# A change to a kernel

A Trainium2 kernel in raw Bass. Each change is traced through the code before it is run; then its result is given, and at the end why.

## The inputs

The reference program's inputs, by name, type and shape:

~~~text
x: float32 [50000, 128]
src: int32 [25000]
dst: int32 [25000]
edge_attr_128: float32 [25000, 128]
L0_gnn_u: float32 [64, 128]
L0_gnn_W0: float32 [128, 384]
L0_gnn_b0: float32 [128]
L0_gnn_W1: float32 [128, 128]
L0_gnn_b1: float32 [128]
L0_gnn_W2: float32 [128, 128]
L0_gnn_b2: float32 [128]
L0_gnn_g0: float32 [128]
L0_gnn_bt0: float32 [128]
L0_gnn_g1: float32 [128]
L0_gnn_bt1: float32 [128]
L0_gnn_g2: float32 [128]
L0_gnn_bt2: float32 [128]
~~~

## The kernel

This version passes the check below. Parts that the changes do not touch are left out, as marked.

~~~python
import math
import concourse.bass as bass
from concourse import mybir
from contextlib import ExitStack
def gnn_resnorm_kernel(nc, x, src, edge_attr, u, W0, b0, W1, b1, W2, b2, g0, bt0, g1, bt1, g2, bt2, table, out):
    fp32, bf16, fp16, i32 = mybir.dt.float32, mybir.dt.bfloat16, mybir.dt.float16, mybir.dt.int32
    ALU = mybir.AluOpType
    ACT = mybir.ActivationFunctionType
    AX = mybir.AxisListType.X
    N, D = x.shape
    E = edge_attr.shape[0]
    P = 128
    BI = 8
    BN = P * BI
    NBF = N // BN
    PL = (N - NBF * BN) // BI
    NB = NBF + 1
    NT = NB * BI
    HT = 4
    HC = HT * P
    NH = 2 * NB
    NHF = 2 * NBF
    ETF = E // P
    EPL = E - ETF * P
    NE = ETF + 1
    EBF = NE // BI
    EB = EBF + 1
    RW = D + 1
    SLOTS = P * NT
    ZT = 14
    ZP = 112
    ZB = (0,) + tuple(range(8, P // 2 + 1, 4))
    NZ = 2 * (len(ZB) - 1)
    EPS = 1e-5
    BEHIND = 7
    PART = 76
    BANKS = 8
    PER = 4
    RING = 4
    FAR = 4.0e7
    RG = NT // HT
    XBANK = (0, 3)
    XLAG = 3
    LEVEL = [min(P // 2, 4 * math.ceil((m + 5.5 * math.sqrt(m) + 3) / 4)) for m in ((b + 1) * BN / 2 / NT for b in range(EB))]
    PIECE = [LEVEL[b] // 4 - 2 for b in range(EB)]
    XH = 2 * EBF
    assert N % BI == 0 and NHF % BANKS == 0 and 0 < PL < P and 0 < EPL < P and HT * P == 512
    assert NE - EBF * BI == HT and EBF % RING == 0 and XH == NBF and NBF % PER == 0 and FAR > E * NT + SLOTS
    assert all((b - a) * NT % (ZP * ZT) == 0 for a, b in zip(ZB, ZB[1:]))
    x_full = x[0:NBF * BN, :].rearrange("(g p s i) f -> p s g (i f)", p=P, s=2, i=HT)
    x_last = x[NBF * BN:N, :].rearrange("(p s i) f -> p s (i f)", s=2, i=HT)
    o_full = out[0:NBF * BN, :].rearrange("(g p s i) f -> p s g (i f)", p=P, s=2, i=HT)
    o_last = out[NBF * BN:N, :].rearrange("(p s i) f -> p s (i f)", s=2, i=HT)
    e_full = edge_attr[0:ETF * P, :].rearrange("(p t) f -> p (t f)", p=P)
    e_last = edge_attr[ETF * P:E, :]
    src_full = src[0:ETF * P].rearrange("(p t) -> p t", p=P)
    src_last = src[ETF * P:E].rearrange("(p t) -> p t", t=1)
    tab = table[0:SLOTS, :].rearrange("(p j) c -> p (j c)", p=P)
    ctx = ExitStack()
    with ctx:
        def sb(name, shape, dt=fp32, where=ctx):
            return where.enter_context(nc.sbuf_tensor(name, shape, dt))
        def sem(name):
            return ctx.enter_context(nc.semaphore(name))
        ident = sb("ident", [P, P])
        lo1_row = sb("lo1_row", [P, P])
        W0aT = sb("W0aT", [P, P])
        vecs = sb("vecs", [P, 10])
        ones3 = sb("ones3", [3, P], bf16)
        stats = sb("stats", [P, NH, 6])
        agg = sb("agg", [P, 2])
        eps = sb("eps", [P, 1])
# ... lines 73 to 77 left out
        ovf = sb("ovf", [P, 1], i32)
        xr = sb("xr", [P, 4, HC])
        tabr = sb("tabr", [P, PER, HT * RW])
        stage = sb("stage", [P, 2, HC])
        oneh = sb("oneh", [P, 2, HC])
        h_last = tabr[:, 2:4, :].rearrange("p a c -> p (a c)")[:, 0:BI * PL]
        W1T, W2T = oneh[:, 0, 0:P], oneh[:, 0, P:2 * P]
        W1S, W2S = oneh[:, 0, 2 * P:3 * P], oneh[:, 0, 3 * P:4 * P]
        lnst = oneh[:, 1, 0:4 * HT * 6].rearrange("p (a i c) -> p a i c", a=2, i=2 * HT)
        lnm = oneh[:, 1, P:P + 4 * 5 * 2 * HT].rearrange("p (a k i) -> p a k i", a=4, k=5)
        ps = ctx.enter_context(nc.psum_tensor("ps", [P, 8, 512], fp32))
        sa = ExitStack()
        with sa:
# ... lines 91 to 100 left out
            before = sb("before", [P, P], bf16, sa)
# ... lines 102 to 114 left out
            most = sb("most", [P, EB * BI], fp32, sa)
            late = sb("late", [P, NE], fp32, sa)
            anylate = sb("anylate", [P, 1], bf16, sa)
            posI = sb("posI", [P, NE], i32, sa)
            zero = sb("zero", [ZP, ZT * RW], fp32, sa)
            wraw = sb("wraw", [P, 3, P], fp32, sa)
            vraw = sb("vraw", [10, P], fp32, sa)
            W0bT = sb("W0bT", [P, P], fp32, sa)
            W0cT = sb("W0cT", [P, P], fp32, sa)
            rcnt = sb("rcnt", [P, NT], fp32, sa)
            rsplit = sb("rsplit", [RG, 3, HC], bf16, sa)
            rleft = sb("rleft", [RG, HC], fp32, sa)
            xT_b = sb("xT_b", [P, HC], fp32, sa)
            tmax = sb("tmax", [P, 1], fp32, sa)
            f_e = sb("f_e", [P, D], fp32, sa)
# ... lines 130 to 134 left out
            f_kb = sb("f_kb", [P, P], fp32, sa)
            f_same = sb("f_same", [P, P], fp32, sa)
            f_earlier = sb("f_earlier", [P, P], fp32, sa)
            f_junk = sb("f_junk", [P, P], fp32, sa)
            f_old = sb("f_old", [P, RW], fp32, sa)
            f_new = sb("f_new", [P, RW], fp32, sa)
        h = sb("h", [P, NHF * HC])
        xT_places = (stage[:, 1, :], xT_b[:])
        rrow = xr[:, 2, :].bitcast(bf16).rearrange("p (a c) -> p a c", a=2)
        zbuf = xr[:, 3, :]
        r_rows = nc.dram_tensor("r_rows", (3, NT * P), bf16, kind="Internal").ap()
        w_in, v_in, src_in = sem("w_in"), sem("v_in"), sem("src_in")
        zero_done = [sem(f"zero_done{c}") for c in range(len(ZB) - 1)]
        scat_done = [sem(f"scat_done{i}") for i in range(RING)]
        e_in = [sem(f"e_in{i}") for i in range(4)]
        px_in = [sem(f"px_in{i}") for i in range(4)]
        px_T, px_Tc, px_M, px_Mc, lo1_ok = sem("px_T"), sem("px_Tc"), sem("px_M"), sem("px_Mc"), sem("lo1_ok")
        r_in = [sem("r_in0"), sem("r_in1")]
        rT_done, rsplit_ok, r_out, rb_done = sem("rT_done"), sem("rsplit_ok"), sem("r_out"), sem("rb_done")
        z_out, add_done, hx_ready, hp_ready = sem("z_out"), sem("add_done"), sem("hx_ready"), sem("hp_ready")
        x_in = [sem(f"x_in{i}") for i in range(4)]
        x2_in = [sem(f"x2_in{i}") for i in range(4)]
        tab_in = [sem(f"tab_in{i}") for i in range(4)]
        w12_in, w12T_done, w12_ok = sem("w12_in"), sem("w12T_done"), sem("w12_ok")
        out_w = [sem(f"out_w{i}") for i in range(4)]
        iota_ok, zero_ok, tri_ok, ident_ok, srcset = (
            sem("iota_ok"), sem("zero_ok"), sem("tri_ok"), sem("ident_ok"), sem("srcset"))
        wT_done, wT_ready, v_done, v_ready, b0_done, bias_ok = (
            sem("wT_done"), sem("wT_ready"), sem("v_done"), sem("v_ready"), sem("b0_done"), sem("bias_ok"))
        oh_ready, tri_done, rank_ready, cmp_done, pos_ready = (
            sem("oh_ready"), sem("tri_done"), sem("rank_ready"), sem("cmp_done"), sem("pos_ready"))
        eT_done, eT_ready, pj_done, rows_ready = sem("eT_done"), sem("eT_ready"), sem("pj_done"), sem("rows_ready")
        dve_s, ovf_ok, rcnt_ok = sem("dve_s"), sem("ovf_ok"), sem("rcnt_ok")
        posf_ok, late_ok, late_sum, dump_ok = sem("posf_ok"), sem("late_ok"), sem("late_sum"), sem("dump_ok")
        turn = sem("turn")
        act_turn = sem("act_turn")
        xT_done, xT_ready, mx_done, oh0_ready, mz_done, st0 = (
            sem("xT_done"), sem("xT_ready"), sem("mx_done"), sem("oh0_ready"), sem("mz_done"), sem("st0"))
        f_zero, f_in, f_got, f_done = sem("f_zero"), sem("f_in"), sem("f_got"), sem("f_done")
        f_T, f_Tc, f_P, f_Pc, f_keys, f_row, f_idx, f_C, f_sum, fch = (
            sem("f_T"), sem("f_Tc"), sem("f_P"), sem("f_Pc"), sem("f_keys"), sem("f_row"), sem("f_idx"), sem("f_C"),
            sem("f_sum"), sem("fch"))
        f_sameok = sem("f_sameok")
# ... lines 178 to 185 left out
        part_ok, wsc_ok = sem("part_ok"), sem("wsc_ok")
        y_ready, sum_done, res_ready, lnst_ok, lnv_ok, lnsd_ok, lnr_ok = (
            sem("y_ready"), sem("sum_done"), sem("res_ready"), sem("lnst_ok"), sem("lnv_ok"), sem("lnsd_ok"),
            sem("lnr_ok"))
        def wait(eng, s, n):
            if not (isinstance(n, int) and n <= 0):
                eng.wait_ge(s, n)
        def np_(q):
            return PL if isinstance(q, int) and q >= NHF else P
        def hcol(q):
            if isinstance(q, int) and q >= NHF:
                return h_last[:, (q - NHF) * HT * PL:(q - NHF + 1) * HT * PL]
            return h[:, bass.ds(q * HC, HC)] if not isinstance(q, int) else h[:, q * HC:(q + 1) * HC]
        def half_of(t, s):
            if isinstance(t, int):
                return t if t >= NHF else t // 2 + t % 2 * NBF
            return (t - s % 2) // 2 + s % 2 * NBF
        def has_x(t, s):
            return s % 2 == 0 or (isinstance(t, int) and t >= NHF)
        def xnum(t):
            return NBF + t - NHF if isinstance(t, int) and t >= NHF else t // 2
        def xtile(n):
            return n * 2 if not isinstance(n, int) or n <= NBF else NHF + n - NBF
        def split_index(t, s):
            return (t - s % 2) // 2
        def z_free(eng, t, s):
            if not (isinstance(t, int) and t < PER):
                eng.wait_ge(z_out if s % 2 else hx_ready, split_index(t - PER, s) + 1)
        def zcol(q):
            if isinstance(q, int):
                return xr[:, q, :] if q < PER else h[:, (q - PER) * HC:(q - PER + 1) * HC]
            return h[:, bass.ds((q - PER) * HC, HC)]
        def halves(eng, step, peel=1, per=PER):
            for q in range(peel * per):
                step(q, q % per)
            with eng.Fori(peel, NHF // per - 1) as it:
                for s in range(per):
                    step(it * per + s, s)
            for q in range(NHF - per, NH):
                step(q, q % per)
        def halves_in_two(eng, step, cut, between, peel=1):
            for q in range(peel * PER):
                step(q, q % PER)
            for a, b in ((peel, cut // PER), (cut // PER, NHF // PER - 1)):
                with eng.Fori(a, b) as it:
                    for s in range(PER):
                        step(it * PER + s, s)
                if b == cut // PER:
                    between()
            for q in range(NHF - PER, NH):
                step(q, q % PER)
        def dve_adds(s):
            return s % PER == 3
        def pair(q, s):
            return (q - s % 2) // 2
        def applied(eng, q):
            q, odd = q
            if not (isinstance(q, int) and q < 0):
                eng.wait_ge(lnv_ready if odd else lna_ready, (q - odd) // 2 + 1)
        def blocks(eng, step, peel=1):
            for b in range(peel * RING):
                step(b, b % RING)
            with eng.Fori(peel, EBF // RING) as it:
                for r_ in range(RING):
                    step(it * RING + r_, r_)
            step(EBF, EBF % RING)
        def last_block(b):
            return isinstance(b, int) and b == EBF
        def first_block(b):
            return isinstance(b, int) and b == 0
        def tiles_of(b):
            return HT if last_block(b) else BI
        def parts_of(b):
            return range(1) if last_block(b) else range(2)
        def tp(t):
            return EPL if isinstance(t, int) and t == ETF else P
        def scattered(r_):
            return 16 * (BI * len(range(r_, EBF, RING)) + (HT if r_ == EBF % RING else 0))
        def clear(eng, c, done):
            for a, b in ((ZB[c], ZB[c + 1]), (P - ZB[c + 1], P - ZB[c])):
                v = table[a * NT:b * NT, :].rearrange("(p k j) c -> p k (j c)", p=ZP, j=ZT)
                eng.dma_start(v, zero[:].unsqueeze(1).to_broadcast([ZP, (b - a) * NT // (ZP * ZT), ZT * RW])).then_inc(done, 16)
        def rebuild(eng, step):
            eng.wait_ge(ovf_ok, 1)
            full = eng.value_load(ovf[0:1, 0:1], min_val=0, max_val=1)
            with eng.If(full):
                with eng.Fori(0, ETF) as t:
                    step(t, P)
                step(ETF, EPL)
                eng.wait_ge(f_done, 16 * NE)
        block = ctx.enter_context(nc.Block())
        @block.sync
        def _(sp):
            sp.dma_start(srcI[:, 0:ETF], src_full).then_inc(src_in, 16)
            sp.wait_ge(srcset, 1)
            sp.dma_start(srcI[0:EPL, ETF:NE], src_last).then_inc(src_in, 16)
            sp.dma_start(wraw[:, 0:3, :].rearrange("p a b -> p (a b)"), W0).then_inc(w_in, 16)
            def load_edges(b, r):
                wait(sp, eT_done, 2 * (b - 3))
                if last_block(b):
                    sp.dma_start(er[:, r, 0:(HT - 1) * D], e_full[:, b * BN:b * BN + (HT - 1) * D]).then_inc(e_in[r], 16)
                    sp.dma_start(er[0:EPL, r, (HT - 1) * D:HT * D], e_last).then_inc(e_in[r], 16)
                else:
                    cols = (slice(b * BN, (b + 1) * BN) if isinstance(b, int) else bass.ds(b * BN, BN))
                    sp.dma_start(er[:, r, :], e_full[:, cols]).then_inc(e_in[r], 16)
            def load_px(i, s):
                wait(sp, px_T, i - 3)
                if isinstance(i, int):
                    sp.dma_start(xr[:, s, :], x_full[:, 1, i, :]).then_inc(px_in[s], 16)
                else:
                    sp.dma_start(xr[:, s, :], x_full[:, 1, bass.ds(i, 1), :]).then_inc(px_in[s], 16)
            def pieces(a, z):
                for c in range(a + 1, z + 1):
                    clear(sp, c, zero_done[c])
# ... lines 300 to 313 left out
            def feed(b, r_):
                i = 2 * (b - XLAG) + 4
                with_x = not (isinstance(b, int) and b < XLAG)
                if isinstance(b, int) and b + 3 < EB:
                    pieces(PIECE[b + 2], PIECE[b + 3])
                if with_x:
                    load_px(i, (2 * (r_ - XLAG) + 4) % PER)
                if not (isinstance(b, int) and b + RING >= EB):
                    load_edges(b + RING, r_)
                if with_x:
                    load_px(i + 1, (2 * (r_ - XLAG) + 5) % PER)
# ... lines 325 to 328 left out
            def load_x(n, s, free):
                wait(sp, xT_done, free)
                if isinstance(n, int) and n >= NBF:
                    sp.dma_start(xr[0:PL, s, :], x_last[:, n - NBF, :]).then_inc(x_in[s], 16)
                else:
                    g = slice(n, n + 1) if isinstance(n, int) else bass.ds(n, 1)
                    sp.dma_start(xr[:, s, :], x_full[:, 0, g, :]).then_inc(x_in[s], 16)
            def load_table(t, s):
                wait(sp, mz_done, t - 3)
                n = HT * RW
                cols = slice(t * n, (t + 1) * n) if isinstance(t, int) else bass.ds(t * n, n)
                sp.dma_start(tabr[:, s, :], tab[:, cols]).then_inc(tab_in[s], 16)
            def load_r(t, s):
                wait(sp, rb_done, t - 1)
                cols = slice(t * HC, (t + 1) * HC) if isinstance(t, int) else bass.ds(t * HC, HC)
                sp.dma_start(rrow[0:3, s % 2, :], r_rows[:, cols]).then_inc(r_in[s % 2], 16)
            sp.wait_ge(px_T, XH)
            load_x(0, 0, 0)
            load_x(1, 1, 0)
            sp.wait_ge(rsplit_ok, 1)
            for k in range(3):
                sp.dma_start(r_rows[k, :].rearrange("(a p l) -> p a l", a=HT, p=RG),
                             rsplit[:, k, :].rearrange("p (a l) -> p a l", a=HT)).then_inc(r_out, 16)
            for r_ in range(RING):
                sp.wait_ge(scat_done[r_], scattered(r_))
            def fetch(t, p):
                wait(sp, f_done, 16 * t)
                v = e_last if isinstance(t, int) else e_full[:, bass.ds(t * D, D)]
                sp.dma_start(f_e[0:p, :], v).then_inc(f_in, 16)
            rebuild(sp, fetch)
            sp.wait_ge(px_Mc, XH)
            sp.wait_ge(r_out, 48)
            load_table(0, 0)
# ... lines 362 to 368 left out
            def more(t, s):
                if not (isinstance(t, int) and t + PER >= NH):
                    load_r(t + PER, s)
                if not (isinstance(t, int) and t + PER >= NH):
                    load_table(t + PER, s)
                if s % 2 == 0 and not (isinstance(t, int) and t // 2 + 3 >= NBF + 2):
                    load_x(split_index(t, s) + 3, 1 - s // 2, split_index(t, s) + 2)
            for t in range(PER):
                more(t, t)
            with sp.Fori(1, NHF // PER - 2) as it:
                for s in range(PER):
                    more(it * PER + s, s)
            for t in range(NHF - 2 * PER, NH):
                more(t, t % PER)
            sp.wait_ge(mz_done, NHF + 1)
            sp.dma_start(tabr[:, 0, 0:P], W1).then_inc(w12_in, 16)
            sp.dma_start(tabr[:, 0, P:2 * P], W2).then_inc(w12_in, 16)
            def rows_of(full, last, q, k):
                if isinstance(q, int):
                    return last[:, q % 2, :] if q >= NHF else full[:, q // NBF, q % NBF, :]
                return full[:, k, bass.ds(q - k * NBF, 1), :]
            def load_x2(q, s, k=None):
                if not dve_adds(s):
                    wait(sp, sum_done, q - 3)
                elif not (isinstance(q, int) and q < PER):
                    sp.wait_ge(res_ready, (q - 3) // PER)
                sp.dma_start(zcol(q)[0:np_(q), :], rows_of(x_full, x_last, q, k)).then_inc(x2_in[s], 16)
            def store(q, s, k=None):
                applied(sp, (q, s % 2))
                sp.dma_start(rows_of(o_full, o_last, q, k), zcol(q)[0:np_(q), :]).then_inc(out_w[s], 16)
            sp.wait_ge(mz_done, NH)
            sp.wait_ge(add_done, NBF)
            for q in range(PER):
                load_x2(q, q)
            def move(q, s, k=None):
                if not (isinstance(q, int) and q + PER >= NH):
                    load_x2(q + PER, s, k)
                if not (isinstance(q, int) and q < BEHIND):
                    store(q - BEHIND, (s - BEHIND) % PER, k)
            for k in range(2):
                for q in range(k * NBF, k * NBF + 3 * PER):
                    move(q, q % PER)
                with sp.Fori(k * NBF // PER + 3, (k + 1) * NBF // PER - 1) as it:
                    for s in range(PER):
                        move(it * PER + s, s, k)
                for q in range((k + 1) * NBF - PER, (k + 1) * NBF):
                    move(q, q % PER)
            for q in range(NHF, NH + BEHIND):
                if q < NH:
                    move(q, q % PER)
                else:
                    store(q - BEHIND, (q - BEHIND) % PER)
            for s in range(PER):
                sp.wait_ge(out_w[s], 16 * len(range(s, NH, PER)))
        @block.gpsimd
        def _(pool):
            nc.gpsimd.memset(srcI[:, ETF:NE], 0).then_inc(srcset, 1)
            nc.gpsimd.iota(iot[:], [[1, NT]], base=0, channel_multiplier=0).then_inc(iota_ok, 1)
            nc.gpsimd.iota(pidx_i[:], [[0, 1]], base=0, channel_multiplier=1).then_inc(iota_ok, 1)
            nc.gpsimd.iota(dump_i[:], [[P, NE]], base=SLOTS, channel_multiplier=1).then_inc(dump_ok, 1)
            for b in range(EB):
                last = nc.gpsimd.memset(most[:, b * BI:(b + 1) * BI], LEVEL[b] - 0.5)
            last.then_inc(dump_ok, 1)
            for b in range(EB):
                for i in range(tiles_of(b)):
                    t = b * BI + i
                    if i == 0 and b == 0:
                        pool.wait_ge(zero_done[0], 32)
                    elif i == (HT if b == 0 else 0):
                        for c in range(PIECE[b - 1] + 1 if b else 1, PIECE[b] + 1):
                            pool.wait_ge(zero_done[c], 32)
                    if b == 0 and i % HT == 0:
                        pool.wait_ge(pos_ready, i // HT + 1)
                    elif i == 0:
                        pool.wait_ge(pos_ready, b + 2)
                    if i % HT == 0:
                        pool.wait_ge(rows_ready, t // HT + 1)
                    pool.indirect_dma_start(
                        out=table[:, :], out_offset=bass.IndirectOffsetOnAxis(ap=posI[0:tp(t), t:t + 1], axis=0),
                        in_=rows[0:tp(t), b % RING, i, :], in_offset=None).then_inc(scat_done[b % RING], 16)
            def gather_scatter(t, p):
                pool.wait_ge(f_zero, 16 * NZ)
                wait(pool, f_done, 16 * t)
                pool.wait_ge(f_idx, t + 1)
                pool.sem_inc(turn, 1)
                pool.indirect_dma_start(out=f_old[0:p, :], out_offset=None, in_=table[0:SLOTS, :],
                                        in_offset=bass.IndirectOffsetOnAxis(ap=f_get[0:p, 0:1], axis=0)).then_inc(f_got, 16)
                pool.wait_ge(f_sum, t + 1)
                pool.sem_inc(turn, 1)
                pool.indirect_dma_start(out=table[:, :], out_offset=bass.IndirectOffsetOnAxis(ap=f_put[0:p, 0:1], axis=0),
                                        in_=f_new[0:p, :], in_offset=None).then_inc(f_done, 16)
# ... lines 460 to 466 left out
            def add0(t, s):
                pool.wait_ge(z_out, split_index(t, s) + 1)
                pool.sem_inc(turn, 1)
                v = hcol(half_of(t, s))
                nc.gpsimd.tensor_tensor(v, v, zbuf, ALU.add).then_inc(add_done, 1)
            pool.wait_ge(px_Mc, XH)
            halves(pool, lambda t, s: None if has_x(t, s) else add0(t, s))
            def moments(k, r, last):
# ... lines 475 to 495 left out
            def shift(k, r, last):
                pn = PL if last else P
                pool.wait_ge(lnrs_ok, k + 1)
                pool.sem_inc(turn, 1)
                nc.gpsimd.tensor_tensor(lnm[0:pn, r, 4, :], lnm[0:pn, r, 0, :], lnm[0:pn, r, 3, :], ALU.mult).then_inc(lnr_ok, 1)
            def pairs(k, r):
                if not (isinstance(k, int) and k == 0):
                    shift(k - 1, (r - 1) % 4, False)
                moments(k, r, isinstance(k, int) and k == NBF)
# ... lines 505 to 512 left out
        def _(act):
# ... lines 514 to 517 left out
            def e_T(b, k):
                hf, n = 2 * b + k, (HT - 1) * P + tp(b * BI + HT - 1 if last_block(b) else b)
                act.wait_ge(eT_done, hf + 1)
                wait(act, pj_done, hf)
                nc.scalar.activation(stage[:, 0, 0:n], ps[:, 3, 0:n], ACT.Copy).then_inc(eT_ready, 1)
            def e_P(b, r_, k):
                hf = 2 * b + k
                if k == 0:
                    if not (isinstance(b, int) and b < RING):
                        act.wait_ge(scat_done[r_], 16 * BI * (b // RING) if isinstance(b, int) else (16 * BI // RING) * (b - r_))
                    n = tiles_of(b)
                    lo1 = lo1F[:, b * BI:b * BI + n] if isinstance(b, int) else lo1F[:, bass.ds(b * BI, BI)]
# ... lines 530 to 537 left out
            def x_T(i, s):
                act.wait_ge(px_T, i + 1)
                wait(act, px_M, i - 1)
                nc.scalar.activation(xT_places[s], ps[:, 4 + 3 * s, :], ACT.Copy).then_inc(px_Tc, 1)
            def x_P(i):
                act.wait_ge(px_M, i + 1)
                nc.scalar.activation(hcol(i + NBF), ps[:, 6, :], ACT.Copy).then_inc(px_Mc, 1)
            def block_copies(b, r_):
                past = lambda k: not (isinstance(b, int) and b < k)
# ... lines 547 to 572 left out
            def copies(t, p):
                act.wait_ge(f_T, t + 1)
                nc.scalar.activation(f_eT[:, 0:p], ps[:, 3, 0:p], ACT.Copy).then_inc(f_Tc, 1)
                act.wait_ge(f_P, t + 1)
                nc.scalar.activation(f_p[0:p, :], ps[0:p, 5, 0:D], ACT.Copy).then_inc(f_Pc, 1)
            rebuild(act, copies)
            def copy_xT(n, s, free):
                act.wait_ge(xT_done, n + 1)
                wait(act, mx_done, free)
                w = HT * np_(xtile(n))
                nc.scalar.activation(stage[:, s, 0:w], ps[:, XBANK[s], 0:w], ACT.Copy).then_inc(xT_ready, 1)
            def relu_x(t, s):
                act.wait_ge(mz_done, t + 1)
                w = HT * np_(t)
                nc.scalar.activation(hcol(half_of(t, s)), ps[:, 4 + s, 0:w], ACT.Relu, bias=bias[:, 0:1]).then_inc(hx_ready, 1)
            def take_z(t, s):
                act.wait_ge(mz_done, t + 1)
                if not (isinstance(t, int) and t < 2):
                    act.wait_ge(add_done, split_index(t - 2, s) + 1)
                nc.scalar.activation(zbuf, ps[:, 4 + s, :], ACT.Copy).then_inc(z_out, 1)
            def relu_p(t, s):
                act.wait_ge(add_done, split_index(t, s) + 1)
                if not isinstance(t, int):
                    act.sem_inc(act_turn, 1)
                v = hcol(half_of(t, s))
                nc.scalar.activation(v, v, ACT.Relu, bias=bias[:, 0:1]).then_inc(hp_ready, 1)
# ... lines 599 to 602 left out
            def layer0(t, s):
                some = lambda k: not (isinstance(t, int) and (t < k or t - k >= NH))
                if s % 2:
                    if not (isinstance(t, int) and t > NHF):
                        copy_xT((t + 3) // 2, (s + 3) // 2 % 2, (t + 1) // 2)
                    if some(1):
                        relu_x(t - 1, s - 1)
                else:
                    if some(1) and not (isinstance(t, int) and t > NHF):
                        take_z(t - 1, (s - 1) % PER)
                    if some(3):
                        relu_p(t - 3, (s - 3) % PER)
# ... lines 615 to 617 left out
            def bn_sqrt(l):
                act.wait_ge(agg_ok, l + 1)
                nc.scalar.activation(bn_std[:], bn_t[:], ACT.Sqrt).then_inc(std_ok, 1)
# ... lines 621 to 623 left out
                def layer(q, s):
                    act.wait_ge(mm[l], q + 1)
                    pn = np_(q)
                    nc.scalar.activation(hcol(q), ps[:, s, 0:HT * pn], ACT.Relu, bias=bias[:, l:l + 1]).then_inc(hr[l], 1)
# ... lines 628 to 631 left out
            def normalise(q, s):
                wait(act, sum_done, q - 1)
                pn = np_(q)
                nc.scalar.activation(stage[:, s % 2, 0:HT * pn], hcol(q), ACT.Identity,
                                     bias=bn_c[:, 2:3], scale=bn_a[:, 2:3]).then_inc(y_ready, 1)
            def ln_sqrt(q, s):
                act.wait_ge(lnv_ok, pair(q, s) + 1)
                pn, r = np_(q), s // 2
                nc.scalar.activation(lnm[0:pn, r, 2, :], lnm[0:pn, r, 1, :], ACT.Sqrt, bias=eps[0:pn, 0:1],
                                     scale=1.0 / D).then_inc(lnsd_ok, 1)
            def ln_apply(q, s):
                act.wait_ge(lnr_ok, pair(q, s) + 1)
                pn, r = np_(q), s // 2
                for j in range(HT):
                    c, i = slice(j * D, (j + 1) * D), s % 2 * HT + j
                    last = nc.scalar.activation(zcol(q)[0:pn, c], ps[0:pn, s, c], ACT.Identity,
                                                bias=lnm[0:pn, r, 4, i:i + 1], scale=lnm[0:pn, r, 3, i:i + 1])
                last.then_inc(lna_ready, 1)
            normalise(0, 0)
            def final(q, s):
                some = lambda k: not (isinstance(q, int) and (q < k or q - k >= NH))
                if s % 2 and some(5):
                    ln_sqrt(q - 5, (s - 5) % BANKS)
                if some(-1):
                    normalise(q + 1, (s + 1) % BANKS)
                if s % 2 == 0 and some(6):
                    ln_apply(q - 6, (s - 6) % BANKS)
# ... lines 659 to 662 left out
        def _(dve):
            chain = [0]
            def link(ins):
                chain[0] += 1
                ins.then_inc(dve_s, 1)
                dve.wait_ge(dve_s, chain[0])
# ... lines 669 to 684 left out
            def onehot(t, i):
                wait(dve, cmp_done, t - 3)
                r, p = i % 4, tp(t)
                sc = (lambda a: a[0:p, t:t + 1]) if isinstance(t, int) else (lambda a: a[:, bass.ds(t, 1)])
                nc.vector.tensor_scalar(ohh[0:p, r, :], hi_row[0:p, :], sc(hiF), None, ALU.is_equal)
                nc.vector.tensor_scalar(ohl[0:p, r, :], lo_row[0:p, :], sc(loF), None, ALU.is_equal).then_inc(oh_ready, 1)
            def select(t, i, r_):
                p = tp(t)
                dve.wait_ge(tri_done, t + 1)
                nc.vector.tensor_tensor_reduce(out=junk[0:p, i % 2, :], in0=ohh[0:p, i % 4, :], in1=ps[0:p, i % 2, 0:NT],
                                               scale=1.0, scalar=0.0, op0=ALU.mult, op1=ALU.add,
                                               accum_out=rank[0:p, r_ % 2, i:i + 1]).then_inc(rank_ready, 1)
            def slots(b, r_, k, i0=0, i1=BI, before_it=None):
                own = slice(i0, i1)
                cols = slice(b * BI + i0, b * BI + i1) if isinstance(b, int) else bass.ds(b * BI, BI)
# ... lines 700 to 702 left out
                if k == 0:
                    dve.wait_ge(rank_ready, b * BI + i1)
                    nc.vector.tensor_tensor(late[:, cols], got, most[:, cols], ALU.is_gt).then_inc(posf_ok, 1)
                    nc.vector.scalar_tensor_tensor(out=even(posf[:, own]), in0=even(got), scalar=float(NT),
# ... lines 707 to 740 left out
            slots(EBF - 1, (EBF - 1) % RING, 2)
            dve.wait_ge(pos_ready, EBF + 1)
            for k in range(3):
                slots(EBF, EBF % RING, k, 0, HT)
            link(nc.vector.tensor_reduce(tmax[:], late[:], axis=AX, op=ALU.max))
            nc.vector.tensor_copy(anylate[:], tmax[:]).then_inc(late_ok, 1)
            dve.wait_ge(cmp_done, NE)
            dve.wait_ge(late_sum, 1)
            nc.vector.tensor_scalar(ovf[:], ps[:, 3, 0:1], 0.5, None, ALU.is_gt).then_inc(ovf_ok, 1)
# ... lines 750 to 757 left out
            def merge(t, p):
                col = (lambda a: a[0:p, t:t + 1]) if isinstance(t, int) else (lambda a: a[:, bass.ds(t, 1)])
                def then(ins, k):
                    ins.then_inc(fch, 1)
                    dve.wait_ge(fch, t * 6 + k)
                wait(dve, f_done, 16 * t)
                key = f_key[0:p, 0:1]
                then(nc.vector.tensor_scalar(key, col(loF), float(NT), None, ALU.mult), 1)
# ... lines 766 to 781 left out
            def onehots(t, s):
                dve.wait_ge(tab_in[s], 16 * (t // PER + 1) if isinstance(t, int) else 4 * (t - s) + 16)
                dve.wait_ge(rb_done, t + 1)
                wait(dve, mz_done, t - 1)
                pn = np_(t)
                for j in range(HT):
                    c = slice(j * P, j * P + pn)
                    last = nc.vector.scalar_tensor_tensor(
                        out=oneh[:, s % 2, c], in0=lo1_row[:, 0:pn], scalar=tabr[:, s, j * RW + D:(j + 1) * RW],
                        in1=ps[:, 1 + s % 2, c], op0=ALU.is_equal, op1=ALU.mult)
                last.then_inc(oh0_ready, 1)
            def stat(l, q, i, ready, n=None):
                dve.wait_ge(ready, i + 1 if n is None else n)
                dst = stats[:, i, :] if isinstance(i, int) else stats[:, bass.ds(i, 1), :].rearrange("p a c -> p (a c)")
                nc.vector.bn_stats(dst, hcol(q)).then_inc(stl[l], 1)
            def gather_first(l, issued=PART):
                both = stats[:, PART - 1, :].rearrange("p (a c) -> p c a", a=2)
                dve.wait_ge(stl[l], issued)
                link(nc.vector.bn_aggr(agg[:], stats[:, 0:PART, :].rearrange("p a c -> p (a c)")))
                nc.vector.memset(both[:, 0, :], PART * HC / 2.0)
                nc.vector.tensor_copy(both[:, 1, :], agg[:, 0:1].to_broadcast([P, 2]))
                nc.vector.tensor_scalar(both[:, 2, :], agg[:, 1:2].to_broadcast([P, 2]), PART * HC / 2.0, None,
                                        ALU.mult).then_inc(part_ok, 1)
            def stat0(t, s):
                x_done = has_x(t, s)
                n = xnum(t) + 1 if x_done else split_index(t, s) + 1
                stat(0, half_of(t, s), t, hx_ready if x_done else hp_ready, n)
            def layer0(t, s):
                some = lambda k: not (isinstance(t, int) and (t < k or t - k >= NH))
                if some(-1):
                    onehots(t + 1, (s + 1) % PER)
                if s % 2 and some(3):
                    stat0(t - 3, (s - 3) % PER)
                if s % 2 == 0 and some(5):
                    stat0(t - 5, (s - 5) % PER)
            dve.wait_ge(px_Mc, XH)
            onehots(0, 0)
            L0_CUT = PART + 8
            halves_in_two(dve, layer0, L0_CUT, lambda: gather_first(0, L0_CUT - 4), peel=2)
            layer0(NH, NH % PER)
            stat0(NHF - 1, (NHF - 1) % PER)
            stat0(NHF, NHF % PER)
            stat0(NH - 1, (NH - 1) % PER)
            def batchnorm(l, W=None, WS=None):
                dve.wait_ge(stl[l], NH)
                dve.wait_ge(part_ok, l + 1)
                link(nc.vector.bn_aggr(agg[:], stats[:, PART - 1:NH, :].rearrange("p a c -> p (a c)")))
                nc.vector.tensor_scalar(bn_t[:], agg[:, 1:2], EPS, None, ALU.add).then_inc(agg_ok, 1)
                dve.wait_ge(std_ok, l + 1)
                link(nc.vector.reciprocal(bn_std[:], bn_std[:]))
                link(nc.vector.tensor_tensor(bn_a[:, l:l + 1], bn_std[:], vecs[:, 4 + 2 * l:5 + 2 * l], ALU.mult))
                if W is not None:
                    nc.vector.tensor_scalar(WS, W, bn_a[:, l:l + 1], None, ALU.mult).then_inc(wsc_ok, 1)
                link(nc.vector.tensor_tensor(bn_t[:], agg[:, 0:1], bn_a[:, l:l + 1], ALU.mult))
                nc.vector.tensor_tensor(bn_c[:, l:l + 1], vecs[:, 5 + 2 * l:6 + 2 * l], bn_t[:], ALU.subtract).then_inc(ac_ok, 1)
            dve.wait_ge(w12T_done, 1)
            nc.vector.tensor_copy(oneh[:, 0, 0:2 * P], ps[:, 0, 0:2 * P]).then_inc(w12_ok, 1)
            dve.wait_ge(w12_ok, 1)
            for l, W, WS in ((1, W1T, W1S), (2, W2T, W2S)):
                batchnorm(l - 1, W, WS)
                dve.wait_ge(bmm_ok, l)
                nc.vector.tensor_tensor(bias[:, l:l + 1], ps[:, 7, 0:1], vecs[:, 1 + l:2 + l], ALU.add).then_inc(fold_ok, 1)
                halves_in_two(dve, lambda q, s: stat(l, q, q, hr[l]), PART, lambda: gather_first(l))
            batchnorm(2)
            def residual(q, s):
                dve.wait_ge(sum_done, q + 1)
                dve.wait_ge(x2_in[s % PER], 16 * (q // PER + 1) if isinstance(q, int) else 4 * (q - s % PER) + 16)
                z = zcol(q)[0:np_(q), :]
                nc.vector.tensor_tensor(z, ps[0:np_(q), s, :], z, ALU.add).then_inc(res_ready, 1)
            def stats_may(q, s):
                if dve_adds(s):
                    dve.wait_ge(res_ready, (q - 3) // PER + 1)
                else:
                    dve.wait_ge(sum_done, q + 1)
                wait(dve, lnm1_ok, pair(q - 2, s))
            def ln_stats(q, s):
                pn = np_(q)
                z = zcol(q) if dve_adds(s) else ps[:, s, :]
                for j in range(HT):
                    last = nc.vector.bn_stats(lnst[0:pn, s // 2 % 2, s % 2 * HT + j, :], z[0:pn, j * D:(j + 1) * D])
                last.then_inc(lnst_ok, 1)
            def rstd(q, s):
                dve.wait_ge(lnsd_ok, pair(q, s) + 1)
                pn, r = np_(q), s // 2
                nc.vector.reciprocal(lnm[0:pn, r, 3, :], lnm[0:pn, r, 2, :]).then_inc(lnrs_ok, 1)
            def ln_apply(q, s):
                dve.wait_ge(lnr_ok, pair(q, s) + 1)
                pn, r = np_(q), s // 2
                for j in range(HT):
                    c, i = slice(j * D, (j + 1) * D), s % 2 * HT + j
                    v = zcol(q)[0:pn, c]
                    last = nc.vector.tensor_scalar(v, v if dve_adds(s) else ps[0:pn, s, c], lnm[0:pn, r, 3, i:i + 1], lnm[0:pn, r, 4, i:i + 1], ALU.mult, ALU.add)
                last.then_inc(lnv_ready, 1)
            def final(q, s):
                some = lambda k: not (isinstance(q, int) and (q < k or q - k >= NH))
                if dve_adds(s) and some(0):
                    residual(q, s)
                if some(0):
                    stats_may(q, s)
                if s % 2 and some(4):
                    ln_apply(q - 4, (s - 4) % BANKS)
                if s % 2 == 0 and some(4):
                    rstd(q - 4, (s - 4) % BANKS)
                if some(0):
                    ln_stats(q, s)
            halves(dve, final, per=BANKS)
            for q in range(NH, NH + 4):
                final(q, q % BANKS)
        @block.tensor
        def _(pe):
            def setup_w():
                pe.wait_ge(ident_ok, 1)
                pe.wait_ge(w_in, 16)
                for k in range(3):
                    last = nc.tensor.transpose(ps[:, 4, k * P:(k + 1) * P], wraw[:, k, :], ident[:])
                last.then_inc(wT_done, 1)
                pe.wait_ge(wT_ready, 1)
            def setup_v():
                pe.wait_ge(v_in, 160)
                pe.wait_ge(px_Tc, XH)
                nc.tensor.transpose(ps[:, 7, 0:10], vraw[:, :], ident[0:10, 0:10]).then_inc(v_done, 1)
                pe.wait_ge(v_ready, 1)
                nc.tensor.matmul(ps[:, 7, 16:17], W0cT[:], vecs[:, 0:1], start=True, stop=True).then_inc(b0_done, 1)
            def transpose_e(b, k, r_):
                hf = 2 * b + k
                if k == 0:
                    n = b // RING + (2 if last_block(b) else 1) if isinstance(b, int) else None
                    pe.wait_ge(e_in[r_], 16 * n if isinstance(b, int) else 4 * (b - r_) + 16)
                wait(pe, eT_ready, hf)
                for i in range(HT):
                    c, p = (k * HT + i) * D, tp(b * BI + i)
                    last = nc.tensor.transpose(ps[:, 3, i * P:i * P + p], er[0:p, r_, c:c + D], ident[0:p, 0:p])
                last.then_inc(eT_done, 1)
            def project_e(b, k, tiles=range(HT)):
                hf = 2 * b + k
                if 0 in tiles:
                    pe.wait_ge(eT_ready, hf + 1)
                    wait(pe, rows_ready, hf)
                for i in tiles:
                    p = tp(b * BI + i)
                    last = nc.tensor.matmul(ps[0:p, 5, i * D:(i + 1) * D], stage[:, 0, i * P:i * P + p], W0bT[:],
                                            start=True, stop=True)
                if HT - 1 in tiles:
                    last.then_inc(pj_done, 1)
            def transpose_x(i, s):
                pe.wait_ge(px_in[s], 16 * (i // PER + 1) if isinstance(i, int) else 4 * (i - s) + 16)
                wait(pe, px_Tc, i - 1)
                for j in range(HT):
                    last = nc.tensor.transpose(ps[:, 4 + 3 * (s % 2), j * P:(j + 1) * P], xr[:, s, j * D:(j + 1) * D], ident[:])
                last.then_inc(px_T, 1)
            def project_x(i, s, parts=range(2)):
                if 0 in parts:
                    pe.wait_ge(px_Tc, i + 1)
                    wait(pe, px_Mc, i)
                for k in parts:
                    c = slice(k * HC // 2, (k + 1) * HC // 2)
                    last = nc.tensor.matmul(ps[:, 6, c], W0aT[:], xT_places[s % 2][:, c], start=True, stop=True)
                if 1 in parts:
                    last.then_inc(px_M, 1)
            def rest(t, i):
                pe.wait_ge(rank_ready, t + 1)
                nc.tensor.matmul(ps[:, i % 2, 0:NT], notbefore[0:tp(t), :], ohh[0:tp(t), i % 4, :],
                                 start=False, stop=False, skip_group_check=True).then_inc(cmp_done, 1)
            def count(b, i):
                t = b * BI + i
                p, first = tp(t), isinstance(t, int) and t == 0
                pe.wait_ge(oh_ready, t + 1)
                nc.tensor.matmul(ps[0:p, i % 2, 0:NT], before[0:p, 0:p], ohh[0:p, i % 4, :],
                                 start=isinstance(t, int) and t < 2, stop=False, skip_group_check=True).then_inc(tri_done, 1)
                nc.tensor.matmul(ps[:, 2, 0:NT], ohl[0:p, i % 4, :], ohh[0:p, i % 4, :],
                                 start=first, stop=isinstance(t, int) and t == NE - 1, skip_group_check=True)
                if not first:
                    rest(t - 1, (i - 1) % BI)
# ... lines 955 to 994 left out
            pe.wait_ge(late_ok, 1)
            pe.wait_ge(eT_ready, 2 * EBF + 1)
            nc.tensor.matmul(ps[:, 3, 0:1], before[:], anylate[:], start=True, stop=False, skip_group_check=True)
            nc.tensor.matmul(ps[:, 3, 0:1], notbefore[:], anylate[:], start=False, stop=True,
# ... lines 999 to 1003 left out
            setup_v()
            pe.wait_ge(rows_ready, 2 * EBF + 1)
            pe.wait_ge(px_Mc, XH)
            def xT(n, s, free):
                pe.wait_ge(x_in[s], 16 * (n // 2 + 1) if isinstance(n, int) else 8 * (n - s) + 16)
                wait(pe, xT_ready, free)
                pn = np_(xtile(n))
                for j in range(HT):
                    last = nc.tensor.transpose(ps[:, XBANK[s], j * pn:(j + 1) * pn], xr[0:pn, s, j * D:(j + 1) * D],
                                               ident[0:pn, 0:pn])
                last.then_inc(xT_done, 1)
            def spread_r(t, s):
                pe.wait_ge(r_in[s % 2], 16 * (t // 2 + 1) if isinstance(t, int) else 8 * (t - s % 2) + 16)
                wait(pe, oh0_ready, t - 1)
                nc.tensor.matmul(ps[:, 1 + s % 2, :], ones3[:], rrow[0:3, s % 2, :], start=True, stop=True).then_inc(rb_done, 1)
            def mz(t, s):
# ... lines 1020 to 1032 left out
            def sums(t, p):
                pe.wait_ge(f_in, 16 * (t + 1))
                nc.tensor.transpose(ps[:, 3, 0:p], f_e[0:p, :], ident[0:p, 0:p]).then_inc(f_T, 1)
                pe.wait_ge(f_Tc, t + 1)
                nc.tensor.matmul(ps[0:p, 5, 0:D], f_eT[:, 0:p], W0bT[:], start=True, stop=True).then_inc(f_P, 1)
                pe.wait_ge(f_keys, t + 1)
                nc.tensor.matmul(ps[0:p, 6, 0:p], f_kb[0:p, 0:p], ident[0:p, 0:p], start=True, stop=True).then_inc(f_row, 1)
                pe.wait_ge(f_Pc, t + 1)
                pe.wait_ge(f_idx, t + 1)
                nc.tensor.matmul(ps[0:p, 7, 0:D], f_same[0:p, 0:p], f_p[0:p, :], start=True, stop=True).then_inc(f_C, 1)
# ... lines 1043 to 1049 left out
            def layer0(t, s):
                if not (isinstance(t, int) and t + 2 >= NH):
                    spread_r(t + 2, (s + 2) % PER)
                if s % 2 and not (isinstance(t, int) and t > NHF):
                    xT((t + 3) // 2, (s + 3) // 2 % 2, (t + 1) // 2)
                mz(t, s)
            halves(pe, layer0)
            pe.wait_ge(w12_in, 32)
            pe.wait_ge(xT_ready, NBF + 2)
            nc.tensor.transpose(ps[:, 0, 0:P], tabr[:, 0, 0:P], ident[:])
            nc.tensor.transpose(ps[:, 0, P:2 * P], tabr[:, 0, P:2 * P], ident[:]).then_inc(w12T_done, 1)
            pe.wait_ge(w12_ok, 1)
            for l, W, WS in ((1, W1T, W1S), (2, W2T, W2S)):
                pe.wait_ge(wsc_ok, l)
                def layer(q, s):
                    wait(pe, hr[l], q - 3)
                    pn = np_(q)
                    nc.tensor.matmul(ps[:, s, 0:HT * pn], WS, hcol(q), start=True, stop=True).then_inc(mm[l], 1)
                    if isinstance(q, int) and q == 0:
                        pe.wait_ge(ac_ok, l)
                        nc.tensor.matmul(ps[:, 7, 0:1], W, bn_c[:, l - 1:l], start=True, stop=True).then_inc(bmm_ok, 1)
                halves(pe, layer)
            pe.wait_ge(hr[2], NH)
            def total3(q, s):
                applied(pe, (q - BANKS, s % 2))
                pn = np_(q)
                if not dve_adds(s):
                    pe.wait_ge(x2_in[s % PER], 16 * (q // PER + 1) if isinstance(q, int) else 4 * (q - s % PER) + 16)
                    nc.tensor.matmul(ps[0:pn, s, :], ident[0:pn, 0:pn], zcol(q)[0:pn, :], start=True, stop=False,
                                     skip_group_check=True)
                pe.wait_ge(y_ready, q + 1)
                for j in range(HT):
                    y, dst = stage[:, s % 2, j * pn:(j + 1) * pn], ps[0:pn, s, j * P:(j + 1) * P]
                    if dve_adds(s):
                        last = nc.tensor.transpose(dst, y, ident[:])
                    else:
                        last = nc.tensor.matmul(dst, y, ident[:], start=False, stop=j == HT - 1, skip_group_check=True)
                last.then_inc(sum_done, 1)
            halves(pe, total3, per=BANKS)
_USED = ["x", "src", "edge_attr_128", "L0_gnn_u", "L0_gnn_W0", "L0_gnn_b0", "L0_gnn_W1", "L0_gnn_b1", "L0_gnn_W2", "L0_gnn_b2",
         "L0_gnn_g0", "L0_gnn_bt0", "L0_gnn_g1", "L0_gnn_bt1", "L0_gnn_g2", "L0_gnn_bt2"]
def kernel(**inputs):
    import numpy as _np
    import concourse.bacc as _bacc
    from concourse import mybir as _mybir
    from concourse.bass_utils import run_bass_kernel_spmd as _run
    nc = _bacc.Bacc("TRN2", target_bir_lowering=False, num_devices=1, dynamic_dma_scratch_size=2048)
    arrays, args = {}, []
    for name in _USED:
        a = _np.ascontiguousarray(inputs[name])
        arrays[f"in_{name}"] = a
        args.append(nc.dram_tensor(f"in_{name}", a.shape, _mybir.dt.from_np(a.dtype), kind="ExternalInput").ap())
    n = inputs["x"].shape[0]
    tiles = (n + 1023) // 1024 * 8
    table = nc.dram_tensor("edge_table", (128 * tiles + 128 * ((inputs["src"].shape[0] + 1023) // 1024 * 8), 129), _mybir.dt.float32, kind="Internal").ap()
    out = nc.dram_tensor("out", inputs["x"].shape, _mybir.dt.float32, kind="ExternalOutput").ap()
    gnn_resnorm_kernel(nc, *args, table, out)
    r = _run(nc, [arrays], core_ids=[0])
    return r.results[0]["out"]
~~~

## The check

Each version is built for the chip and then run in the instruction-level simulator with its race detector on. The run must end, and the outputs must be finite and agree with the reference within bounds. A version can fail by a data race, a semaphore race, a deadlock, NaN or inf, wrong values, a read of memory that it has not written, or a refusal by the build. The simulator fills memory that was never written with NaN and refuses most reads of bytes that still belong to an earlier tile.

## Change 1, to the kernel above

~~~diff
--- before.py
+++ after.py
@@ -33,6 +33,7 @@
     NZ = 2 * (len(ZB) - 1)
     EPS = 1e-5
     BEHIND = 7
+    AHEAD = 6
     PART = 76
     BANKS = 8
     PER = 4
@@ -45,7 +46,7 @@
     PIECE = [LEVEL[b] // 4 - 2 for b in range(EB)]
     XH = 2 * EBF
     assert N % BI == 0 and NHF % BANKS == 0 and 0 < PL < P and 0 < EPL < P and HT * P == 512
-    assert NE - EBF * BI == HT and EBF % RING == 0 and XH == NBF and NBF % PER == 0 and FAR > E * NT + SLOTS
+    assert NE - EBF * BI == HT and EBF % RING == 0 and XH == NBF and NBF % BANKS == 0 and FAR > E * NT + SLOTS
     assert all((b - a) * NT % (ZP * ZT) == 0 for a, b in zip(ZB, ZB[1:]))
     x_full = x[0:NBF * BN, :].rearrange("(g p s i) f -> p s g (i f)", p=P, s=2, i=HT)
     x_last = x[NBF * BN:N, :].rearrange("(p s i) f -> p s (i f)", s=2, i=HT)
@@ -153,7 +154,7 @@
         rT_done, rsplit_ok, r_out, rb_done = sem("rT_done"), sem("rsplit_ok"), sem("r_out"), sem("rb_done")
         z_out, add_done, hx_ready, hp_ready = sem("z_out"), sem("add_done"), sem("hx_ready"), sem("hp_ready")
         x_in = [sem(f"x_in{i}") for i in range(4)]
-        x2_in = [sem(f"x2_in{i}") for i in range(4)]
+        x2_in = [sem(f"x2_in{i}") for i in range(BANKS)]
         tab_in = [sem(f"tab_in{i}") for i in range(4)]
         w12_in, w12T_done, w12_ok = sem("w12_in"), sem("w12T_done"), sem("w12_ok")
         out_w = [sem(f"out_w{i}") for i in range(4)]
@@ -213,8 +214,12 @@
                 eng.wait_ge(z_out if s % 2 else hx_ready, split_index(t - PER, s) + 1)
         def zcol(q):
             if isinstance(q, int):
-                return xr[:, q, :] if q < PER else h[:, (q - PER) * HC:(q - PER + 1) * HC]
-            return h[:, bass.ds((q - PER) * HC, HC)]
+                if q < AHEAD:
+                    return xr[:, q, :] if q < PER else tabr[:, q - PER, 0:HC]
+                return h[:, (q - AHEAD) * HC:(q - AHEAD + 1) * HC]
+            return h[:, bass.ds((q - AHEAD) * HC, HC)]
+        def x2_there(eng, q, s):
+            eng.wait_ge(x2_in[s], 16 * (q // BANKS + 1) if isinstance(q, int) else 2 * (q - s) + 16)
         def halves(eng, step, peel=1, per=PER):
             for q in range(peel * per):
                 step(q, q % per)
@@ -388,10 +393,7 @@
                     return last[:, q % 2, :] if q >= NHF else full[:, q // NBF, q % NBF, :]
                 return full[:, k, bass.ds(q - k * NBF, 1), :]
             def load_x2(q, s, k=None):
-                if not dve_adds(s):
-                    wait(sp, sum_done, q - 3)
-                elif not (isinstance(q, int) and q < PER):
-                    sp.wait_ge(res_ready, (q - 3) // PER)
+                wait(sp, y_ready, q - AHEAD + 1)
                 sp.dma_start(zcol(q)[0:np_(q), :], rows_of(x_full, x_last, q, k)).then_inc(x2_in[s], 16)
             def store(q, s, k=None):
                 applied(sp, (q, s % 2))
@@ -400,22 +402,25 @@
             sp.wait_ge(add_done, NBF)
             for q in range(PER):
                 load_x2(q, q)
+            sp.wait_ge(w12T_done, 1)
+            for q in range(PER, AHEAD):
+                load_x2(q, q)
             def move(q, s, k=None):
-                if not (isinstance(q, int) and q + PER >= NH):
-                    load_x2(q + PER, s, k)
+                if not (isinstance(q, int) and q + AHEAD >= NH):
+                    load_x2(q + AHEAD, (s + AHEAD) % BANKS, k)
                 if not (isinstance(q, int) and q < BEHIND):
                     store(q - BEHIND, (s - BEHIND) % PER, k)
             for k in range(2):
-                for q in range(k * NBF, k * NBF + 3 * PER):
-                    move(q, q % PER)
-                with sp.Fori(k * NBF // PER + 3, (k + 1) * NBF // PER - 1) as it:
-                    for s in range(PER):
-                        move(it * PER + s, s, k)
-                for q in range((k + 1) * NBF - PER, (k + 1) * NBF):
-                    move(q, q % PER)
+                for q in range(k * NBF, k * NBF + BANKS):
+                    move(q, q % BANKS)
+                with sp.Fori(k * NBF // BANKS + 1, (k + 1) * NBF // BANKS - 1) as it:
+                    for s in range(BANKS):
+                        move(it * BANKS + s, s, k)
+                for q in range((k + 1) * NBF - BANKS, (k + 1) * NBF):
+                    move(q, q % BANKS)
             for q in range(NHF, NH + BEHIND):
                 if q < NH:
-                    move(q, q % PER)
+                    move(q, q % BANKS)
                 else:
                     store(q - BEHIND, (q - BEHIND) % PER)
             for s in range(PER):
@@ -845,7 +850,7 @@
             batchnorm(2)
             def residual(q, s):
                 dve.wait_ge(sum_done, q + 1)
-                dve.wait_ge(x2_in[s % PER], 16 * (q // PER + 1) if isinstance(q, int) else 4 * (q - s % PER) + 16)
+                x2_there(dve, q, s)
                 z = zcol(q)[0:np_(q), :]
                 nc.vector.tensor_tensor(z, ps[0:np_(q), s, :], z, ALU.add).then_inc(res_ready, 1)
             def stats_may(q, s):
@@ -1074,7 +1079,7 @@
                 applied(pe, (q - BANKS, s % 2))
                 pn = np_(q)
                 if not dve_adds(s):
-                    pe.wait_ge(x2_in[s % PER], 16 * (q // PER + 1) if isinstance(q, int) else 4 * (q - s % PER) + 16)
+                    x2_there(pe, q, s)
                     nc.tensor.matmul(ps[0:pn, s, :], ident[0:pn, 0:pn], zcol(q)[0:pn, :], start=True, stop=False,
                                      skip_group_check=True)
                 pe.wait_ge(y_ready, q + 1)
~~~

### Trace

1. Hunks, in order.
 - `AHEAD = 6` is added.
 - The assert becomes `NBF % BANKS == 0`.
 - `x2_in` grows from 4 semaphores to 8.
 - `zcol` gains a third home: q 0..3 in `xr`, 4..5 in `tabr[:, 0:2, 0:HC]`, later q in `h` at tile q-6 instead of q-4. The register form becomes `h[:, bass.ds((q - AHEAD) * HC, HC)]`. `x2_there` is new.
 - `load_x2` waits on `y_ready` instead of `sum_done`/`res_ready`.
 - A wait on `w12T_done` comes before loads 4 and 5.
 - `move` loads q+6. Its loops are recut from 12 peeled steps with Fori bodies of 4 to 8 peeled steps with Fori bodies of 8.
 - `residual` and `total3` call `x2_there`.

2. Counts of `x2_there`. For an int q the value is `16 * (q // BANKS + 1)`; for a register it is `2 * (q - s) + 16`. At q=8, s=0 this is 32; at q=19, s=3 it is 48. Both equal 16 times the number of loads on that semaphore. `total3`, `residual` and `move` all take s as q%8, and `move` uses `(s + AHEAD) % BANKS`. The counts agree.

3. May load q overwrite `h` tile q-6? The wait is `wait(sp, y_ready, q - AHEAD + 1)`, so q=6 needs `y_ready` 1. That is `normalise(0)` complete, the reader of `hcol(0)`. At q=NH-1=NHF+1 the tile is NHF-5, inside `h`. Earlier readers are the layer-2 statistics; the printed `batchnorm(2)` waits `stl[2]` at NH before it makes `ac_ok`. The wait joining `ac_ok` to `normalise` is not printed.

4. Is `tabr[:, 0:2]` free for tiles 4 and 5? Slot 0 last holds W1 and W2, read by the two transposes whose second one gives `w12T_done`; `sp.wait_ge(w12T_done, 1)` covers it. Slot 1's last table is t=NHF+1, covered by `sp.wait_ge(mz_done, NH)`. `h_last` uses `tabr[:, 2:4]`, which is disjoint. A row has 4*129 = 516 columns, so `0:HC` fits. PE gives `w12T_done` after `w12_in` 32, which SP issued earlier, so no cycle arises. This place closes.

5. Is each pair of loads on one `x2_in[s]` ordered? Load q+8 waits `y_ready` q+3, so `normalise(q+2)` is done, and that waited `sum_done` q+1. For PE-added tiles `total3(q)` had waited on load q, which closes those. For s=3 or 7, `total3(q)` skips `x2_there`; only `residual(q)` on VectorE waits on load q. Example: load 11 needs `y_ready` 6, hence `sum_done` 4, hence `total3(3)`, which never looked at `x2_in[3]`.
 Other links: SP has done `store(q - 6)`, which needs `ln_apply(q-6)` on VectorE, issued in `final(q-2)`, before `residual(q)`. ScalarE's `ln_sqrt(q-5)` rests on statistics up to q-4. Neither reaches `residual(q)`. The removed wait `sp.wait_ge(res_ready, (q - 3) // PER)` made that link. So load 11 can increment `x2_in[3]` while VectorE's wait for 16 is still open and load 3 is not known to have landed. The Trainium skill's DMA page warns of just this: two DMAs in flight sharing one semaphore can fill each other's count. A possible semaphore race stands.

6. Do the recut Fori bodies in `move` keep their row halves? For k=0 the register q runs 8..NBF-9, so loads reach at most NBF-3, inside half 0; stores begin at 1. For k=1 the register q starts at NBF+8, so stores start at NBF+1, inside half 1. `rows_of` is correct.

7. Does the register form of `zcol` only meet tiles that live in `h`? It needs q ≥ AHEAD = 6, since it ignores `xr` and `tabr`.
 SP: `for q in range(k * NBF, k * NBF + BANKS)` peels q=0..7. The Fori starts at trip 1, so q=8 calls `store(q - BEHIND, ...)` with a register value of 1. Then `zcol` gives `h[:, bass.ds((1 - 6) * 512, 512)]`, a column offset of -2560. Stores 1..5, in q=8..12, have offsets -2560, -2048, -1536, -1024 and -512. The old loop peeled 12, so its first register store was 5, at (5-4)*512 = 512, inside `h`.

8. VectorE is tested the same way. `halves(dve, final, per=BANKS)` has peel=1, so the register body starts at q=8. At q=9, s=1, `ln_apply(q - 4, (s - 4) % BANKS)` passes a register value of 5 with s=5. Its `zcol` is `h` at (5-6)*512 = -512, where the old mapping gave +512. The instruction writes normalised tile 5 there instead of into `tabr[:, 1]`. At q=11 the tile is 7, offset 512, which is correct. PE's register trips start at tile 8. ScalarE's `ln_apply(q - 6)` depends on its loop call, which is left out.

9. What do the negative columns hit? `h` is entered after the `sa` scope has closed, and the last tensors entered before that scope are `tabr`, `stage`, `oneh`. If allocation is stacked, column -512 of `h` is `oneh[:, 1, :]`, which carries `lnst` and `lnm`, and -2560 reaches into `tabr`. Such a layout would give a clobbered statistic and wrong output rows. Whatever the layout, the access lies outside `h`, on the first trip of an unconditional loop and on every schedule. Bounds come from constants, so the offset range is known when the loop is built.

10. Ranking. The certain fault is the register `zcol` with tiles 1..5, whose offsets run from -2560 to -512: SP's stores at q=8..12 and VectorE's `ln_apply` at q=9. It does not depend on timing. The `x2_in[3]`/`x2_in[7]` ordering is a second fault that a race detector could name. An access below the start of `h` should be met first, reported as out of bounds; a plain refusal at build, or wrong values if nothing checks the offset, are the nearest alternatives. The forecast is a failure by an access out of bounds.

Verdict before the run: it reads memory that it has not written, or goes out of bounds (chance of passing: 3 in 100).

### Result

The version was refused by the build.

~~~text
IndexError: For AP AP { tensor: Py(0x7f15bfc49d00), offset: Int(0), ap: BoxedI64Pairs([[49152, 128], [1, 49152]]), const_val: None, runtime_checks: RuntimeChecks(None), dep_tracking_offset: None }, index DynSlice for dimension 1 may be out of range: dim.start bounded by [Some(-2560), 9728] may be negative. This range may be overly conservative - you can refine it with nc.s_assert_within/ge/le()
  line 418, in _: move(it * BANKS + s, s, k)
  line 412, in move: store(q - BEHIND, (s - BEHIND) % PER, k)
  line 400, in store: sp.dma_start(rows_of(o_full, o_last, q, k), zcol(q)[0:np_(q), :]).then_inc(out_w[s], 16)
  line 220, in zcol: return h[:, bass.ds((q - AHEAD) * HC, HC)]
~~~

## Trying a fix

Step 7 found this: the bound -2560 is `(1 - 6) * 512`, from `store(q - BEHIND, ...)` at q=8 in `move`. Both SP and VectorE (step 8) need a second peeled group, so register tiles start at 9 and 12. Step 5's `x2_in` race also needs `res_ready` back.

~~~diff
--- before.py
+++ after.py
@@ -395,4 +395,6 @@
             def load_x2(q, s, k=None):
                 wait(sp, y_ready, q - AHEAD + 1)
+                if dve_adds(s):
+                    wait(sp, res_ready, (q - BANKS + 1) // PER)
                 sp.dma_start(zcol(q)[0:np_(q), :], rows_of(x_full, x_last, q, k)).then_inc(x2_in[s], 16)
             def store(q, s, k=None):
@@ -412,7 +414,7 @@
                     store(q - BEHIND, (s - BEHIND) % PER, k)
             for k in range(2):
-                for q in range(k * NBF, k * NBF + BANKS):
+                for q in range(k * NBF, k * NBF + 2 * BANKS):
                     move(q, q % BANKS)
-                with sp.Fori(k * NBF // BANKS + 1, (k + 1) * NBF // BANKS - 1) as it:
+                with sp.Fori(k * NBF // BANKS + 2, (k + 1) * NBF // BANKS - 1) as it:
                     for s in range(BANKS):
                         move(it * BANKS + s, s, k)
@@ -890,5 +892,5 @@
                 if some(0):
                     ln_stats(q, s)
-            halves(dve, final, per=BANKS)
+            halves(dve, final, peel=2, per=BANKS)
             for q in range(NH, NH + 4):
                 final(q, q % BANKS)
~~~

Register trips now start at q=16, so the smallest column offset is (9 - 6) * 512 on SP and (13 - 6) * 512 for VectorE's `ln_apply`. Load 11 waits `res_ready` 1, hence `residual(3)`, whose tile was loaded long before, so no cycle arises. ScalarE's loop is left out; tile 2 at q=8 would have been negative under the old mapping too, so it likely peels two groups already. An unseen ordering gap is the remaining risk. Chance of passing: 85 in 100.

The patched version passed the check.

The pass confirms that no register slice now starts below `h`, so the patch cures the fault; the patched version was not run on a chip. The `res_ready` wait was not tested alone. It gives up a little of the freedom to load tiles 11, 15, 19 and so on early; for tiles 3 and 7 its count is not positive, so `wait` emits nothing. The second pass of `move` is peeled further than its stores need. The forecast's word on ScalarE's loop is a guess at left-out lines, which the pass fits.

## Why change 1 failed

The builder bounds a register slice's start from the loop's limits and refuses one that may be negative. The register form of `zcol` therefore holds only from tile `AHEAD` on. Before the change that limit was tile 4: SP peeled 12 steps, so its first register store was tile 5, and VectorE's first register `ln_apply` was also tile 5, both at column 512.

On a chip. The build refuses this version, so no program exists and nothing reaches a chip.

The trace in hindsight. Steps 7 and 8 found the cause and the exact -2560. Step 10 chose the wrong outcome: "An access below the start of `h` should be met first, reported as out of bounds". Step 9 had already written "the offset range is known when the loop is built", so "a plain refusal at build" belonged first. Step 9's guess about `oneh` and `tabr` and step 8's "writes normalised tile 5 there" describe events that never occur.

The second fault of step 5, two loads open on `x2_in[3]`, was shown by no run, because the refusal came first. The patched version closes it: `wait(sp, res_ready, (q - BANKS + 1) // PER)` makes load 11 wait for `res_ready` 1, which is `residual(3)`, so its increment is ordered after VectorE's wait for load 3.

To carry over. When a change raises the tile index at which a register-indexed buffer begins, recompute the lowest lagged index in each loop's first register trip and peel until the slice start computed from it is not negative. A slice start whose lower bound, taken from the loop limits, is negative is refused at build, before any out-of-bounds access; where that bound is only too conservative, the message offers an assertion to refine it.
